# A change to a kernel

A Trainium2 kernel in raw Bass for eight cores. Each change is traced through the code before it is run; then its result is given, and at the end why.

## The inputs

From the reference program:

~~~python
kernel_name = 'mk_flamingo_gated_d1_seqx_r8_214b67'
~~~

The reference program's inputs, by name, type and shape, before any split over the cores:

~~~text
x: float32 [32, 64, 256]
ctx_2048: float32 [32, 64, 256]
g_xattn: float32 [1]
g_ffn: float32 [1]
L0_xattn_Wq: float32 [512, 64]
L0_xattn_Wkv: float32 [1024, 64]
L0_xattn_Wout: float32 [64, 512]
L0_xattn_bout: float32 [64]
L0_ffn_gate_w: float32 [8, 256]
L0_ffn_w1: float32 [8, 128, 256]
L0_ffn_w2: float32 [8, 256, 128]
L0_ffn_w3: float32 [8, 128, 256]
L0_ffn_ws1: float32 [128, 256]
L0_ffn_ws2: float32 [256, 128]
L0_ffn_ws3: float32 [128, 256]
~~~

## The kernel

This version passes the check below. Parts that the changes do not touch are left out, as marked.

~~~python
from contextlib import ExitStack
import numpy as np
import concourse.bass as bass
from concourse import mybir
F32 = mybir.dt.float32
F32R = mybir.dt.float32r
ALU = mybir.AluOpType
ACT = mybir.ActivationFunctionType
AX = mybir.AxisListType
CORES = 8
P = 128
B_ALL, C, N = 32, 64, 256
B = B_ALL // CORES
HEADS, DH = 8, 64
E_ROUTED, INTER = 8, 128
EXPERTS = E_ROUTED + 1
D = N
PAIRS = B // 2
TOK = B * C
JB = N // P
DB = D // P
EPS = 1e-5
LAG = 2
SECONDS_AFTER = {4: [0], 5: [1], 6: [2, 3], 7: [4], 8: [5, 6], 9: [7], 10: [8]}
SPLIT_AFTER = {4: [2], 5: [3, 4], 6: [5], 7: [6]}
ADDED_AFTER = {3: [0], 4: [1], 5: [2], 6: [3], 7: [4], 8: [5]}
LATE = EXPERTS - 2
EARLY = 4
BUSY = {"start": 18, "products": 3, "keys": 4, "weights": 0, "values": 0, "tokens": 4}
G_BUFS = LAG + 1
SPLIT_IN = {1: [0], 2: [1], 3: [2], 4: [3], 5: [4, 5], 6: [6], 7: []}
AT_ONCE = 1
W_COLS = 2 * DB * INTER + D
UC = C + 1
K_ID, K_SEL, K_EARLIER = 0, P, P + 2
K_GATE = K_EARLIER + E_ROUTED ** 2
K_BO = K_GATE + 2
K_ROUTE = K_BO + 1
K_COLS = K_ROUTE + DB * E_ROUTED
HALF = HEADS // 2
HALVES, DUOS = 2 * B, 4 * B
LAST = B - 1
TURNS = range(1, HALVES)
MAX_ROWS = C + 2
COLS = 64
GROUPS = [(0, 1, 2), (3, 4, 5), (6, 7)]
LAST_GROUPS = [(0, 1), (2, 3), (4,), (5,), (6,), (7,)]
NG = len(GROUPS)
LAST_BANKS = NG * LAST + len(LAST_GROUPS) - 2
RING_PAIRS = 3
def uses_in(n):
    scores, maxima, keys = -n % RING_PAIRS, (1 - n) % RING_PAIRS, (2 - n) % RING_PAIRS
    other = [("Y", 0, keys)] if n == HALVES - 3 else [("V", n // 2, keys)] if n % 2 == 0 else []
    if n == 1:
        uses = [("S", 2 * n + 3, maxima), ("G", n + 2, keys), ("P", 2 * n + 1, scores), ("M", n + 1, keys), ("S", 2 * n + 4, maxima)]
    else:
        uses = [("P", 2 * n, scores), ("G", n + 2, keys), ("S", 2 * n + 3, maxima), ("M", n + 1, scores if other else keys)]
        uses += [*other, ("S", 2 * n + 4, maxima), ("P", 2 * n + 1, scores)]
    if n == HALVES - 2:
        uses += [("X", 0, maxima)]
    many = {"P": DUOS, "S": 2 * HALVES, "G": HALVES, "V": B, "M": HALVES, "Y": 1, "X": 1}
    return [((use, i), pair) for use, i, pair in uses if i < many[use] and (use, i) not in HEAD]
HEAD = {("G", 0): 0, ("S", 0): 1, ("S", 1): 2, ("G", 1): 0, ("M", 0): 2, ("P", 0): 1, ("V", 0): 2, ("S", 2): 0, ("P", 1): 1,
        ("S", 3): 2, ("G", 2): 0, ("M", 1): 1, ("S", 4): 1, ("P", 2): 2}
PAIRS_USED = [*HEAD.items()] + [use for n in TURNS for use in uses_in(n)]
RING, PAIR_OF = [[used[k] for used in PAIRS_USED] for k in range(2)]
RING_AT = {use: n for n, use in enumerate(RING)}
EARLIER = [max((m for m in range(n) if PAIR_OF[m] == PAIR_OF[n]), default=None) for n in range(len(RING))]
def groups_of(b):
    return GROUPS if b < LAST else LAST_GROUPS
def group_of(b, h):
    grp = [h in heads for heads in groups_of(b)].index(True)
    return groups_of(b)[grp], NG * b + grp
def normed(m):
    return m + 1 if m < NG * LAST else NG * LAST + LAST_GROUPS[m - NG * LAST][-1] + 1
def shape_constants():
    k = np.zeros((P, K_GATE), np.float32)
    k[:, K_ID:K_ID + P] = np.eye(P)
    for p in range(2):
        k[[p, C + p], K_SEL + p] = 1
    k[:, K_EARLIER:K_GATE] = np.tri(E_ROUTED, k=-1).reshape(-1)
    return k
def need(eng, sem, value):
    if value > 0:
        eng.wait_ge(sem, value)
def build(nc, wqk, wvo, small, xc, xres, w_all, out):
    with ExitStack() as stack:
        def sb(name, shape, dt=F32):
            return stack.enter_context(nc.sbuf_tensor(name, shape, dt))
        def sem(name):
            return stack.enter_context(nc.semaphore(name))
# ... lines 92 to 135 left out
        xt = sb("xt", [P, DB, TOK])
        xth = sb("xth", [P, DB, TOK], F32R)
        xtl = sb("xtl", [P, DB, TOK], F32R)
        logit = sb("logit", [P, PAIRS, E_ROUTED])
        top = sb("top", [P, PAIRS])
# ... lines 141 to 153 left out
        ring_banks = stack.enter_context(nc.psum_tensor("ring_banks", [P, RING_PAIRS, 2, 512], F32))
        pa_banks = stack.enter_context(nc.psum_tensor("pa_banks", [P, 2, 512], F32))
        pa = [pa_banks[:, t, :] for t in range(2)]
        phu = [ring_banks[:, 2, 0, :], ring_banks[:, 2, 1, :], ring_banks[:, 0, 1, :], ring_banks[:, 1, 1, :]]
        def gate_of(e):
            return phu[e % len(phu)][:, 0:TOK]
        def up_of(e):
            return phu[(e + (e == EXPERTS - 1)) % len(phu)][:, TOK:2 * TOK]
        def by_tokens(e):
            return phu[e].rearrange("p (t m i) -> p t m i", t=PAIRS, i=INTER)
        def by_pairs(t):
            return t.rearrange("p (t i) -> p t i", t=PAIRS)
        def gate_and_up(e):
            return [by_tokens(e)[:, :, m, :] for m in range(2)] if e < EARLY else [by_pairs(gate_of(e)), by_pairs(up_of(e))]
        py = [pa, [ring_banks[:, q, 0, :] for q in range(2)]]
        def result_of(e, t):
            return (phu[2 + t] if e == LATE else py[t][min(e, LATE) % 2])[:, 0:D]
        mprod = ring_banks[:, 2, :, 0:HEADS // 4 * C].rearrange("p i (k c) -> p i k c", c=C)
        nprod = pa_banks[:, :, 0:HEADS // 2 * C].rearrange("p o (k c) -> p o k c", c=C)
        wvo_in, small_in, x0_in, c0_in, xc1_in, xc_in, xr_in = (sem(f"{n}_in") for n in ("wvo", "small", "x0", "c0", "xc1", "xc", "xr"))
        wqk_in = [sem(f"wqk_in{i}") for i in range(2)]
# ... lines 175 to 196 left out
        cl_done = sem("cl_done")
        ring_filled = sem("ring_filled")
        kh_done = sem("kh_done")
        kl_done = sem("kl_done")
# ... lines 201 to 216 left out
        tn_done = sem("tn_done")
        turn_filled = sem("turn_filled")
        xt_done = sem("xt_done")
        xth_done = sem("xth_done")
        xtl_done = sem("xtl_done")
        lg_done = sem("lg_done")
        hidden_turned = sem("hidden_turned")
# ... lines 224 to 239 left out
        ghi_done = sem("ghi_done")
        glo_done = sem("glo_done")
        glo_late = sem("glo_late")
        comb_done = sem("comb_done")
        y2_filled = [sem(f"y2_filled{t}") for t in range(PAIRS)]
        ys_done = sem("ys_done")
        y2_done = [sem(f"y2_done{t}") for t in range(PAIRS)]
        out_done = sem("out_done")
        def rows_of(g):
            return slice(C * g, C * g + C)
        def ring_of(use, i):
            return ring_banks[:, PAIR_OF[RING_AT[use, i]], :, :]
        def filled(eng, use, i):
            eng.wait_ge(ring_filled, RING_AT[use, i] + 1)
        def turned_rows(t):
            return (ring_of("X", t) if t < PAIRS - 1 else pa_banks)[:, 0:DB, 0:P]
        def by_duos(t):
            return t[:, :, :].rearrange("r (i p g) c -> r p i (g c)", p=2, g=2)
        def by_halves(t):
            return t.rearrange("r p (i g) c -> r p i (g c)", g=2)
        def w1_of(w, m, db):
            return w[:, (m * DB + db) * INTER:(m * DB + db + 1) * INTER]
        def w13_of(w, db):
            return w[:, 0:2 * DB * INTER].rearrange("p (m d i) -> p d m i", m=2, i=INTER)[:, db, :, :]
        def split_of(e):
            return (glo_early, e + 1) if e < EARLY else (glo_done, e - EARLY + 1) if e < LATE else (glo_late, e - LATE + 1)
        def w2_of(w):
            return w[:, 2 * DB * INTER:]
        def sums_bank(m):
            return ring_banks[:, m - LAST_BANKS, 0, :] if m >= LAST_BANKS else pa[m % 2]
        def group_units(t, heads):
            return t[:, 0:len(heads) * JB * UC].rearrange("p (k c) -> p k c", c=UC)
        def sums_of(t):
            return ring_banks[:, 0, 0, 0:N] if t == PAIRS - 1 else ring_of("Y", t)[:, 0, 0:N]
        def logits_of(t):
            return ring_banks[:, 1, 0, E_ROUTED * t:E_ROUTED * (t + 1)]
        ZEROS = 2 + 2
        block = stack.enter_context(nc.Block())
# ... lines 278 to 298 left out
        def _(pe):
            def keep_busy(times, banks):
                for _ in range(times):
                    pe.matmul(banks[0:1, 0, 0:N], zeros[:, :], zeros[:, :].broadcast_to([P, N]), start=True, stop=True)
            def key_projections(i):
                pe.wait_ge(wqk_in[i], 16)
                for k in range(2 * i, 2 * i + 2):
                    for odd in range(2):
                        rows = rows_of(odd)
                        mm = pe.matmul(mprod[rows, i, k - 2 * i, :], wqk_s[rows, k, 0:C], wqk_s[rows, k, C:2 * C], start=True, stop=True)
                mm.then_inc(mprod_done, 1)
            def value_projections():
                pe.wait_ge(wvo_in, 16)
                for k in range(HEADS // 2):
                    for to in range(2):
                        for odd in range(2):
                            rows = rows_of(odd)
                            mm = pe.matmul(nprod[rows_of(to), odd, k, :], wvo_s[rows, k, 0:C], wvo_s[rows, k, C:2 * C], start=True, stop=True)
                mm.then_inc(nprod_done, 1)
            order = iter(RING)
            def ring(use, i):
                if (use, i) not in RING_AT:
                    return
                assert next(order) == (use, i)
                turn = RING_AT[use, i]
                if EARLIER[turn] is not None:
                    last, j = RING[EARLIER[turn]]
                    pe.wait_ge(*{"P": (exp_done, j + 1), "S": (max_done, j + 1), "G": (kl_done, j + 1), "V": (u_done, j + 1),
                                 "M": (mi_done, j + 1), "Y": (res_done, j + 1), "X": (xt_done, j + 1)}[last])
                product = {"P": duo_scores, "S": hi_scores, "G": keys, "V": values, "M": max_rows, "Y": turn_sums, "X": turn_tokens}[use]
                product(ring_of(use, i), i).then_inc(ring_filled, 1)
            def keys(banks, m):
                b, i = divmod(m, 2)
                if m == 0:
# ... lines 333 to 344 left out
            def values(banks, b):
                if b == 0:
                    keep_busy(BUSY["weights"], banks)
                    pe.wait_ge(nl_done, 1)
                pe.wait_ge(cl_done, b + 1)
                for step, (rows_t, w) in enumerate(((ch, nh), (ch, nl), (cl, nh))):
                    for jb in range(JB):
                        rows = rows_of(jb)
                        mm = pe.matmul(banks[:, jb, :], rows_t[b][rows, P * jb:P * jb + P], w[rows, :, :].rearrange("r h c -> r (h c)"),
                                       start=(step == 0), stop=(step == 2))
                return mm
            def hi_scores(banks, s):
                m, ib = divmod(s, JB)
                b = m // 2
                if s == 0:
                    keep_busy(BUSY["keys"], banks)
                pe.wait_ge(kh_done, m + 1)
                pe.wait_ge(xh_done, b + 1)
# ... lines 363 to 368 left out
            def max_rows(banks, m):
                if m == 0:
                    keep_busy(BUSY["values"], banks)
                pe.wait_ge(max_done, JB * (m + 1))
                if m == 0:
                    pe.wait_ge(consts_done, 1)
                    pe.wait_ge(zero_done, ZEROS)
                for ib in range(JB):
                    for s in range(2):
                        rows = rows_of(s)
                        mm = pe.matmul(banks[0:MAX_ROWS, s, C * ib:C * ib + C], nmax[m % 2][rows, ib, 0:MAX_ROWS], ident_r[rows, C * s:C * s + C], start=True, stop=True)
                return mm
            def duo_products(banks, d):
                m, p = divmod(d, 2)
                b = m // 2
                pe.wait_ge(kl_done, m + 1)
                pe.wait_ge(xl_done, b + 1)
                for step, (w, moving) in enumerate(((kh, xh), (kl, xh), (kh, xl))):
                    for jb in range(JB):
                        for g in range(2):
                            rows = rows_of(g)
                            pe.matmul(banks[:, g, N * jb:N * jb + N], w[m % 3][rows, p, P * jb:P * jb + P], moving[b][rows, :],
                                      start=(step == 0 and jb == 0), stop=False)
            def duo_scores(banks, d):
                m, p = divmod(d, 2)
                if d not in (0, 2):
                    duo_products(banks, d)
                pe.wait_ge(mi_done, m + 1)
                if d == 0:
                    pe.wait_ge(sel_done, 1)
                for g in range(2):
                    rows = rows_of(g)
                    mm = pe.matmul(banks[:, g, :].rearrange("j (b i) -> j b i", i=N), sel[rows, p, :],
                                   mx[m % 2][rows, :].unsqueeze(1).broadcast_to([C, JB, N]), start=False, stop=True)
                return mm
            def weighted(d):
                if not 0 <= d < DUOS:
                    return
                b, k = divmod(d, 4)
                pe.wait_ge(exp_done, d + 1)
                if k == 0:
                    pe.wait_ge(u_done, b + 1)
                for g in range(2):
                    h = 2 * k + g
                    heads, m = group_of(b, h)
                    if h == heads[0] and 2 <= m < LAST_BANKS:
                        pe.wait_ge(norm_done, normed(m - 2))
                    units = group_units(sums_bank(m), heads)
                    for ib in range(JB):
                        for jb in range(JB):
                            for q in range(0, P, COLS):
                                mm = pe.matmul(units[q:q + COLS, JB * heads.index(h) + ib, :], ex[d % 4][:, g, jb, P * ib + q:P * ib + q + COLS], u[b % 2][:, jb, h, :],
                                               start=(jb == 0), stop=(jb == JB - 1))
                    mm.then_inc(av_filled, 1)
            def turn_sums(banks, t):
                pe.wait_ge(acc_done[0], t + 1)
                pe.wait_ge(*((norm_done, NG * LAST + HEADS) if t == PAIRS - 1 else (acc_done[1], t + 1)))
                for ib in range(JB):
                    mm = pe.transpose(sums_of(t)[:, P * ib:P * ib + P], acc[t][:, ib, :, :].rearrange("p b c -> p (b c)"), kst[:, K_ID:K_ID + P])
                return mm
            def turn_tokens(banks, t):
                for db in range(DB):
                    pe.wait_ge(tn_done, DB * t + db + 1)
                    mm = pe.transpose(turned_rows(t)[:, db, :], tn[:, t, P * db:P * db + P], kst[:, K_ID:K_ID + P])
                    if db < DB - 1:
                        mm.then_inc(turn_filled, 1)
                return mm
            def route(t):
                pe.wait_ge(xt_done, t + 1)
                for db in range(DB):
                    gate_t = kst[:, K_ROUTE + E_ROUTED * db:K_ROUTE + E_ROUTED * (db + 1)]
                    mm = pe.matmul(logits_of(t), xt[:, db, P * t:P * t + P], gate_t, start=(db == 0), stop=(db == DB - 1))
                return mm
            def hidden_by_tokens(e, t):
                cols, products = slice(P * t, P * t + P), by_tokens(e)[:, t, :, :]
                pe.wait_ge(wl_done, e + 1)
                for db in range(DB):
                    pe.wait_ge(xth_done, DB * t + db + 1)
                    pe.matmul(products, xth[:, db, cols], w13_of(w_hi[e], db), start=(db == 0), stop=False)
                    pe.matmul(products, xth[:, db, cols], w13_of(w_lo[e], db), start=False, stop=False)
                for db in range(DB):
                    pe.wait_ge(xtl_done, DB * t + db + 1)
                    mm = pe.matmul(products, xtl[:, db, cols], w13_of(w_hi[e], db), start=False, stop=(db == DB - 1))
                return mm
            def turn_hidden(e):
                pe.wait_ge(g_done, e + 1)
                for t in range(PAIRS):
                    mm = pe.transpose(phu[e][:, P * t:P * t + P], g[e % G_BUFS][:, P * t:P * t + P], kst[:, K_ID:K_ID + P])
                mm.then_inc(hidden_turned, 1)
            def first(e):
                pe.wait_ge(wl_done, e + 1)
                if e - len(phu) in range(EARLY):
                    pe.wait_ge(glo_early, e - len(phu) + 1)
                else:
                    need(pe, g_done, e - len(phu) + 1 + (e == EXPERTS - 1))
                for m, bank_ in enumerate((gate_of(e), up_of(e))):
                    for db in range(DB):
                        pe.matmul(bank_, w1_of(w_hi[e], m, db), xth[:, db, :], start=(db == 0), stop=False)
                        pe.matmul(bank_, w1_of(w_lo[e], m, db), xth[:, db, :], start=False, stop=False)
                    for db in range(DB):
                        mm = pe.matmul(bank_, w1_of(w_hi[e], m, db), xtl[:, db, :], start=False, stop=(db == DB - 1))
                    if e == EXPERTS - 1 and m == 0:
                        mm.then_inc(gate_filled, 1)
                mm.then_inc(hu_filled, 1)
            pe.wait_ge(nothing_done, 1)
            keep_busy(BUSY["start"], ring_of("G", 0))
            for i in range(2):
                key_projections(i)
            ring("G", 0)
            ring("S", 0)
            ring("S", 1)
            ring("G", 1)
            value_projections()
            pe.wait_ge(max_done, 1)
            duo_products(ring_of("P", 0), 0)
            ring("M", 0)
            ring("P", 0)
            ring("V", 0)
            ring("S", 2)
            ring("P", 1)
            ring("S", 3)
            ring("G", 2)
            weighted(0)
            ring("M", 1)
            pe.wait_ge(max_done, 4)
            duo_products(ring_of("P", 2), 2)
            ring("S", 4)
            ring("P", 2)
            for n in TURNS:
                if n > 1:
                    ring("P", 2 * n)
                if n == 1:
                    ring("S", 2 * n + 3)
                    weighted(1)
                    ring("G", n + 2)
                    ring("P", 2 * n + 1)
                    ring("M", n + 1)
                    ring("S", 2 * n + 4)
                    continue
                ring("G", n + 2)
                ring("S", 2 * n + 3)
                weighted(2 * n - 2)
                weighted(2 * n - 1)
                ring("M", n + 1)
                if n == HALVES - 3:
                    ring("Y", 0)
                if n % 2 == 0:
                    ring("V", n // 2)
                ring("S", 2 * n + 4)
                ring("P", 2 * n + 1)
                if n == HALVES - 2:
                    ring("X", 0)
            weighted(DUOS - 2)
            weighted(DUOS - 1)
            hidden_by_tokens(0, 0)
            turn_sums(None, PAIRS - 1).then_inc(ring_filled, 1)
            for e in range(1, EARLY):
                hidden_by_tokens(e, 0)
            route(0)
            keep_busy(BUSY["tokens"], pa_banks)
            turn_tokens(None, PAIRS - 1).then_inc(ring_filled, 1)
            def second(e):
                pe.wait_ge(*split_of(e))
                if e == 0:
                    pe.wait_ge(lg_done, 1)
                for t in range(PAIRS):
                    if e != LATE:
                        need(pe, (y2_done[0], ys_done)[t], min(e, LATE) - 1)
                    rows, y = slice(P * t, P * t + P), result_of(e, t)
                    pe.matmul(y, gh[e % G_BUFS][:, rows], w2_of(w_hi[e]), start=True, stop=False)
                    pe.matmul(y, gh[e % G_BUFS][:, rows], w2_of(w_lo[e]), start=False, stop=False)
                    mm = pe.matmul(y, gl[e % G_BUFS][:, rows], w2_of(w_hi[e]), start=False, stop=True)
                    mm.then_inc(y2_filled[t], 1)
            for e in range(EARLY):
                hidden_by_tokens(e, PAIRS - 1).then_inc(hu_filled, 1)
                if e == 0:
                    route(PAIRS - 1).then_inc(ring_filled, 1)
                if e >= LAG:
                    turn_hidden(e - LAG)
# ... lines 548 to 555 left out
        def _(act):
            def context_high(b):
                act.wait_ge(*((c0_in, 16) if b == 0 else (xc1_in, 16) if b == 1 else (xc_in, 16)))
                act.activation(ch[b][:, :], xc_s[:, b, 1, :], ACT.Copy).then_inc(ch_done, 1)
            def key_weights_high(i):
                act.wait_ge(mprod_done, i + 1)
                act.activation(mh[:, 2 * i:2 * i + 2, :], mprod[:, i, :, :], ACT.Copy).then_inc(mh_done, 1)
            def value_weights_high():
                act.wait_ge(nprod_done, 1)
                act.activation(by_duos(nh), by_halves(nprod), ACT.Copy).then_inc(nh_done, 1)
            def keys_high(m):
                if not 0 <= m < HALVES:
                    return
                filled(act, "G", m)
                act.activation(kh[m % 3][:, :, :], ring_of("G", m)[:, :, 0:N], ACT.Copy).then_inc(kh_done, 1)
            def max_in(m):
                if not 0 <= m < HALVES:
                    return
                filled(act, "M", m)
                if m < 2:
                    act.wait_ge(mz_done, m + 1)
                act.activation(mx[m % 2][0:MAX_ROWS, :].rearrange("r (b s i) -> r b s i", s=2, i=C),
                               ring_of("M", m)[0:MAX_ROWS, :, 0:JB * C].rearrange("r s (b i) -> r b s i", i=C), ACT.Copy).then_inc(mi_done, 1)
            def expo(d):
                if not 0 <= d < DUOS:
                    return
                filled(act, "P", d)
                need(act, av_filled, 2 * (d - 4) + 2)
                act.activation(ex[d % 4][:, :, :, :].rearrange("j g b i -> j g (b i)"), ring_of("P", d), ACT.Exp).then_inc(exp_done, 1)
            def values_out(b):
                if b >= B:
                    return
                filled(act, "V", b)
                need(act, av_filled, HEADS * (b - 1))
                act.activation(u[b % 2][:, :, :, 0:C], ring_of("V", b).rearrange("p b (h c) -> p b h c", c=C), ACT.Copy).then_inc(u_done, 1)
            def weights_high(e):
                act.wait_ge(w_in[e], 16)
                act.activation(w_hi[e][:, :], w_raw[e][:, :], ACT.Copy).then_inc(wh_done, 1)
            def turned_high(t):
                for db in range(DB):
                    if db < DB - 1:
                        act.wait_ge(turn_filled, (DB - 1) * t + db + 1)
                    elif t < PAIRS - 1:
                        filled(act, "X", t)
                    else:
                        act.wait_ge(ring_filled, len(RING) + 2)
                    act.activation(xth[:, db, P * t:P * t + P], turned_rows(t)[:, db, :], ACT.Copy).then_inc(xth_done, 1)
            def turned(t):
                act.wait_ge(xtl_done, DB * (t + 1))
                act.activation(xt[:, :, P * t:P * t + P], turned_rows(t), ACT.Copy).then_inc(xt_done, 1)
            act.dma_start(xc_s[:, 0, 0, :], xc[:, 0, 0, :]).then_inc(x0_in, 16)
            act.dma_start(xc_s[:, 0, 1, :], xc[:, 0, 1, :]).then_inc(c0_in, 16)
            key_weights_high(0)
            context_high(0)
            key_weights_high(1)
            keys_high(0)
            act.wait_ge(small_in, 16)
            act.activation(sel[:, :, :], kst[:, K_SEL:K_SEL + 2].unsqueeze(2).broadcast_to([P, 2, P]), ACT.Copy).then_inc(sel_done, 1)
            keys_high(1)
            value_weights_high()
            max_in(0)
            context_high(1)
            expo(0)
            values_out(0)
            expo(1)
            keys_high(2)
            max_in(1)
            act.activation(tg[:, :], kst[:, K_GATE:K_GATE + 2], ACT.Tanh).then_inc(tanh_done, 1)
            for n in TURNS:
                expo(2 * n)
                keys_high(n + 2)
                if n > 1:
                    for e in SPLIT_IN[n]:
                        weights_high(e)
                max_in(n + 1)
                if n % 2 == 0:
                    values_out(n // 2)
                if n % 2 and (n + 3) // 2 < B:
                    context_high((n + 3) // 2)
                expo(2 * n + 1)
                if n == 1:
                    weights_high(0)
                if n == HALVES - 2:
                    turned_high(0)
                    turned(0)
            for e in range(HALVES - 1, EXPERTS):
                weights_high(e)
            turned_high(PAIRS - 1)
            turned(PAIRS - 1)
            def tanh_half(e):
                act.wait_ge(*((hu_filled, e + 1) if e < EXPERTS - 1 else (gate_filled, 1)))
                need(act, hs_done, e - 1)
                act.activation(by_pairs(th[e % 2][:, :]), gate_and_up(e)[0], ACT.Tanh, scale=0.5).then_inc(th_done, 1)
            def hidden_high(e):
                act.wait_ge(*((hidden_turned, e + 1) if e < EARLY else (g_done, e + 1)))
                need(act, y2_filled[1], e - G_BUFS + 1)
                act.activation(gh[e % G_BUFS][:, :], phu[e][:, 0:TOK] if e < EARLY else g[e % G_BUFS][:, :], ACT.Copy).then_inc(ghi_done, 1)
            def result_out(e):
                act.wait_ge(y2_filled[1], e + 1)
                act.wait_ge(comb_done, 1)
                need(act, y2_done[1], e - 1)
                act.activation(ys[e % 2][:, :], result_of(e, 1), ACT.Copy, scale=comb[:, 1, e:e + 1]).then_inc(ys_done, 1)
            for e in range(EARLY):
                tanh_half(e)
# ... lines 660 to 677 left out
        def _(dve):
# ... lines 679 to 682 left out
            def stats(b):
                dve.wait_ge(*((x0_in, 16) if b == 0 else (xc1_in, 16) if b == 1 else (xc_in, 16)))
                dve.bn_stats(bn6[:, b, :], xc_s[:, b, 0, :]).then_inc(bn_done, 1)
            def aggregate(b):
                dve.wait_ge(bn_done, b + 1)
                dve.bn_aggr(mv[:, b, :], bn6[:, b, :]).then_inc(stats_done, 1)
            def norm_high(b):
                dve.wait_ge(rstd_done, min(b + 1, 3))
                dve.tensor_scalar(xh[b][:, :], xc_s[:, b, 0, :], mv[:, b, 0:1], rstd[:, b:b + 1], ALU.subtract, ALU.mult).then_inc(xh_done, 1)
            def norm_full(b):
                dve.tensor_scalar(xn[b][:, :], xc_s[:, b, 0, :], mv[:, b, 0:1], rstd[:, b:b + 1], ALU.subtract, ALU.mult).then_inc(xn_done, 1)
            def key_weights_low(i):
                dve.wait_ge(mh_done, i + 1)
                dve.tensor_tensor(ml[:, 2 * i:2 * i + 2, :], mprod[:, i, :, :], mh[:, 2 * i:2 * i + 2, :].bitcast(F32), ALU.subtract).then_inc(ml_done, 1)
            def value_weights_low():
                dve.wait_ge(nh_done, 1)
                dve.tensor_tensor(by_duos(nl), by_halves(nprod), by_duos(nh).bitcast(F32), ALU.subtract).then_inc(nl_done, 1)
            def keys_low(m):
                if not 0 <= m < HALVES:
                    return
                dve.wait_ge(kh_done, m + 1)
                dve.tensor_tensor(kl[m % 3][:, :, :], ring_of("G", m)[:, :, 0:N], kh[m % 3][:, :, :].bitcast(F32), ALU.subtract).then_inc(kl_done, 1)
            def maxima(s):
                if not 0 <= s < 2 * HALVES:
                    return
                m, ib = divmod(s, JB)
                filled(dve, "S", s)
                columns = nmax[m % 2][:, ib, :].rearrange("i (g c) -> i g c", c=C)[:, :, 0:2]
                dve.tensor_reduce(columns, ring_of("S", s).rearrange("i g (p j) -> i g p j", j=N), AX.X, ALU.max, negate=True).then_inc(max_done, 1)
            def denominators(b, grp):
                heads, m = groups_of(b)[grp], NG * b + grp
                dve.wait_ge(av_filled, HEADS * b + heads[-1] + 1)
                at = JB * heads[0]
                dve.reciprocal(rz[:, b, at:at + JB * len(heads)], group_units(sums_bank(m), heads)[:, :, C]).then_inc(rz_done, 1)
            def divide(b, grp):
                heads, m = GROUPS[grp], NG * b + grp
                dve.wait_ge(rz_done, m + 1)
                need(dve, acc_done[b % 2], b // 2)
                units, at = JB * len(heads), JB * heads[0]
                dve.tensor_tensor(o[b % 2].rearrange("p h b c -> p (h b) c")[:, at:at + units, :], group_units(sums_bank(m), heads)[:, :, 0:C],
                                  rz[:, b, at:at + units].unsqueeze(2).broadcast_to([P, units, C]), ALU.mult).then_inc(norm_done, 1)
            def divide_and_add(grp):
                heads, m = groups_of(LAST)[grp], NG * LAST + grp
                dve.wait_ge(rz_done, m + 1)
                for h in heads:
                    need(dve, norm_done, NG * LAST + h if h > 0 else 0)
                    for ib in range(JB):
                        unit, at = JB * heads.index(h) + ib, JB * h + ib
                        total, part, rest = acc[LAST // 2][:, ib, LAST % 2, :], group_units(sums_bank(m), heads)[:, unit, 0:C], rz[:, LAST, at:at + 1]
                        if h == 0:
                            ins = dve.tensor_scalar(total, part, rest, None, ALU.mult)
                        else:
                            ins = dve.scalar_tensor_tensor(out=total, in0=part, scalar=rest, in1=total, op0=ALU.mult, op1=ALU.add)
                    ins.then_inc(norm_done, 1)
            def normalized(d):
                if not 0 <= d < DUOS:
                    return
                b, k = divmod(d, 4)
                if b < LAST:
                    if k > 0:
                        denominators(b, k - 1)
                        divide(b, k - 1)
                else:
                    for grp, heads in enumerate(LAST_GROUPS):
                        if heads[-1] // 2 == k:
                            denominators(b, grp)
                            divide_and_add(grp)
            def residual(t):
                if t < PAIRS - 1:
                    filled(dve, "Y", t)
                else:
                    dve.wait_ge(ring_filled, len(RING) + 1)
                dve.wait_ge(xr_done, 1)
                dve.scalar_tensor_tensor(out=x1[:, t, :], in0=sums_of(t), scalar=tg[:, 0:1], in1=xr[:, t, :],
                                         op0=ALU.mult, op1=ALU.add).then_inc(res_done, 1)
                dve.wait_ge(res_done, t + 1)
                dve.bn_stats(bn6t[:, t, :], x1[:, t, :]).then_inc(bnt_done, 1)
                dve.wait_ge(bnt_done, t + 1)
                dve.bn_aggr(mvt[:, t, :], bn6t[:, t, :]).then_inc(statt_done, 1)
            def token_norm(t):
                dve.wait_ge(rstdt_done, t + 1)
                for db in range(DB):
                    cols = slice(P * db, P * db + P)
                    dve.tensor_scalar(tn[:, t, cols], x1[:, t, cols], mvt[:, t, 0:1], rstdt[:, t:t + 1], ALU.subtract, ALU.mult).then_inc(tn_done, 1)
            def turned_low(t):
                cols = slice(P * t, P * t + P)
                for db in range(DB):
                    dve.wait_ge(xth_done, DB * t + db + 1)
                    dve.tensor_tensor(xtl[:, db, cols], turned_rows(t)[:, db, :], xth[:, db, cols].bitcast(F32), ALU.subtract).then_inc(xtl_done, 1)
            def logits_out():
                dve.wait_ge(ring_filled, len(RING) + 3)
                dve.tensor_copy(logit[:, :, :].rearrange("p t e -> p (t e)"), ring_banks[:, 1, 0, 0:PAIRS * E_ROUTED]).then_inc(lg_done, 1)
            stats(0)
            aggregate(0)
            key_weights_low(0)
            dve.wait_ge(ch_done, 1)
            dve.tensor_tensor(cl[0][:, :], xc_s[:, 0, 1, :], ch[0][:, :].bitcast(F32), ALU.subtract).then_inc(cl_done, 1)
            key_weights_low(1)
            norm_high(0)
            norm_full(0)
            keys_low(0)
            maxima(0)
            maxima(1)
            value_weights_low()
            keys_low(1)
            stats(1)
            aggregate(1)
            maxima(2)
            norm_high(1)
            maxima(3)
            keys_low(2)
            maxima(4)
            for n in TURNS:
                maxima(2 * n + 3)
                keys_low(n + 2)
                if n == HALVES - 2:
                    token_norm(0)
                if n == 2:
                    norm_high(2)
                    norm_full(2)
                if n > 1:
                    normalized(2 * n - 2)
                normalized(2 * n - 1)
                if n == HALVES - 3:
                    residual(0)
                if n == HALVES - 2:
                    turned_low(0)
                maxima(2 * n + 4)
                if n == 1:
                    for b in range(2, B):
                        stats(b)
                    for b in range(2, B):
                        aggregate(b)
                if n == 3:
                    norm_high(B - 1)
                    norm_full(B - 1)
                if n == 4:
                    dve.wait_ge(tanh_done, 1)
                    dve.tensor_tensor(tgb[:, :], tg[:, 0:1], kst[:, K_BO:K_BO + 1], ALU.mult).then_inc(tg_done, 1)
                    dve.tensor_scalar(hgf[:, :], tg[:, 1:2], 0.5, None, ALU.mult).then_inc(tg_done, 1)
                    dve.wait_ge(tg_done, 2)
                    dve.tensor_copy(comb[:, :, 0], hgf[:, :].broadcast_to([P, PAIRS])).then_inc(tg_done, 1)
            normalized(DUOS - 2)
            normalized(DUOS - 1)
            residual(PAIRS - 1)
            token_norm(PAIRS - 1)
            turned_low(PAIRS - 1)
            def hidden_gate(e):
                dve.wait_ge(th_done, e + 1)
                dve.scalar_tensor_tensor(out=by_pairs(hs[e % 2][:, :]), in0=by_pairs(th[e % 2][:, :]), scalar=1.0, in1=gate_and_up(e)[0],
                                         op0=ALU.add, op1=ALU.mult).then_inc(hs_done, 1)
            def hidden_up(e):
                dve.wait_ge(hs_done, e + 1)
                if e == EXPERTS - 1:
                    dve.wait_ge(hu_filled, e + 1)
                if e >= G_BUFS:
                    dve.wait_ge(*split_of(e - G_BUFS))
                dve.tensor_tensor(by_pairs(g[e % G_BUFS][:, :]), by_pairs(hs[e % 2][:, :]), gate_and_up(e)[1], ALU.mult).then_inc(g_done, 1)
            def hidden_low_early(e):
                dve.wait_ge(ghi_done, e + 1)
                dve.tensor_tensor(gl[e % G_BUFS][:, :], phu[e][:, 0:TOK], gh[e % G_BUFS][:, :].bitcast(F32), ALU.subtract).then_inc(glo_early, 1)
            def add_expert(e, t):
                dve.wait_ge(y2_filled[t], e + 1)
                need(dve, y2_done[t], e)
                dve.scalar_tensor_tensor(out=x1[:, t, :], in0=result_of(e, t), scalar=comb[:, t, e:e + 1], in1=x1[:, t, :],
                                         op0=ALU.mult, op1=ALU.add).then_inc(y2_done[t], 1)
            def over_experts(t):
                return t[:, :].unsqueeze(2).broadcast_to([P, PAIRS, E_ROUTED])
            def hidden_low_late(e):
                dve.wait_ge(ghi_done, e + 1)
                dve.tensor_tensor(gl[e % G_BUFS][:, :], g[e % G_BUFS][:, :], gh[e % G_BUFS][:, :].bitcast(F32), ALU.subtract).then_inc(glo_late, 1)
            hidden_gate(0)
            hidden_up(0)
# ... lines 856 to 862 left out
            dve.wait_ge(top_done, 1)
            dve.tensor_tensor(left[:, :, :], logit[:, :, :], over_experts(top), ALU.subtract).then_inc(left_done, 1)
            dve.tensor_tensor(beats[:, :, :, :], others, own, ALU.is_gt).then_inc(beats_done, 1)
            hidden_gate(1)
# ... lines 867 to 905 left out
        def _(pool):
# ... lines 907 to 912 left out
            def rstd_of(bs, at):
                pool.wait_ge(stats_done, bs.stop)
                pool.tensor_tensor(ve[:, bs], mv[:, bs, 1], eps[:, bs], ALU.add).then_inc(ve_done, 1)
                pool.wait_ge(ve_done, at + 2)
                pool.tensor_tensor(rstd[:, bs], ve[:, bs], minus_half[:, bs], ALU.pow).then_inc(rstd_done, 1)
            def context_low(b):
                pool.wait_ge(ch_done, b + 1)
                pool.tensor_tensor(cl[b][:, :], xc_s[:, b, 1, :], ch[b][:, :].bitcast(F32), ALU.subtract).then_inc(cl_done, 1)
            def x_low(b):
                pool.wait_ge(xn_done, b + 1)
                pool.wait_ge(xh_done, b + 1)
                pool.tensor_tensor(xl[b][:, :], xn[b][:, :], xh[b][:, :].bitcast(F32), ALU.subtract).then_inc(xl_done, 1)
            def weights_low(e):
                pool.wait_ge(wh_done, e + 1)
                pool.tensor_tensor(w_lo[e][:, :], w_raw[e][:, :], w_hi[e][:, :].bitcast(F32), ALU.subtract).then_inc(wl_done, 1)
            def add_first_heads(b):
                pool.wait_ge(norm_done, NG * b + 2)
                s = o[b % 2].rearrange("p h b c -> p h (b c)")
                pool.tensor_tensor(s[:, 0:3, :], s[:, 0:3, :], s[:, 3:6, :], ALU.add).then_inc(add_done, 1)
                pool.wait_ge(add_done, 2 * b + 1)
                pool.tensor_tensor(s[:, 0, :], s[:, 0, :], s[:, 2, :], ALU.add).then_inc(add_done, 1)
            def add_last_heads(b):
                pool.wait_ge(norm_done, NG * (b + 1))
                pool.wait_ge(add_done, 2 * (b + 1))
                pool.tensor_tensor(o[b % 2][:, 0:2, :, :], o[b % 2][:, 0:2, :, :], o[b % 2][:, HEADS - 2:HEADS, :, :], ALU.add).then_inc(two_done, 1)
                pool.wait_ge(two_done, b + 1)
                pool.tensor_tensor(acc[b // 2][:, :, b % 2, :], o[b % 2][:, 0, :, :], o[b % 2][:, 1, :, :], ALU.add).then_inc(acc_done[b % 2], 1)
            def residual_x():
                pool.wait_ge(xr_in, 16)
                pool.wait_ge(tg_done, 1)
                pool.tensor_tensor(xr[:, :, :].rearrange("p t d -> p (t d)"), xr[:, :, :].rearrange("p t d -> p (t d)"),
                                   tgb[:, :].broadcast_to([P, PAIRS * D]), ALU.add).then_inc(xr_done, 1)
            def token_rstd(t):
                pool.wait_ge(statt_done, t + 1)
                pool.tensor_tensor(vet[:, t:t + 1], mvt[:, t, 1:2], eps[:, 0:1], ALU.add).then_inc(vet_done, 1)
                pool.wait_ge(vet_done, t + 1)
                pool.tensor_tensor(rstdt[:, t:t + 1], vet[:, t:t + 1], minus_half[:, 0:1], ALU.pow).then_inc(rstdt_done, 1)
# ... lines 950 to 952 left out
            x_low(0)
            context_low(1)
            rstd_of(slice(1, 2), 2)
            pool.wait_ge(rstd_done, 2)
            pool.tensor_scalar(xn[1][:, :], xc_s[:, 1, 0, :], mv[:, 1, 0:1], rstd[:, 1:2], ALU.subtract, ALU.mult).then_inc(xn_done, 1)
            x_low(1)
            for n in TURNS:
                if n == 5:
                    residual_x()
                if n % 2 and (n + 3) // 2 < B:
                    context_low((n + 3) // 2)
                if n % 2 == 0 and n // 2 + 1 < B:
                    x_low(n // 2 + 1)
                if n == 1:
                    rstd_of(slice(2, B), 3)
                for e in SPLIT_IN[n][:1]:
                    weights_low(e)
                if n % 2 == 0:
                    add_first_heads(n // 2 - 1)
                    add_last_heads(n // 2 - 1)
                if n == HALVES - 3:
                    token_rstd(0)
                for e in SPLIT_IN[n][1:]:
                    weights_low(e)
            weights_low(LATE)
            weights_low(EXPERTS - 1)
            token_rstd(PAIRS - 1)
            def hidden_low(e):
                pool.wait_ge(ghi_done, e + 1)
                need(pool, y2_filled[1], e - G_BUFS + 1)
                pool.tensor_tensor(gl[e % G_BUFS][:, :], g[e % G_BUFS][:, :], gh[e % G_BUFS][:, :].bitcast(F32), ALU.subtract).then_inc(glo_done, 1)
            def add_result(e):
                pool.wait_ge(ys_done, e + 1)
                need(pool, y2_done[1], e)
                pool.tensor_tensor(x1[:, 1, :], x1[:, 1, :], ys[e % 2][:, :], ALU.add).then_inc(y2_done[1], 1)
            for e in range(EARLY, EXPERTS - 1):
                add_result(e - EARLY)
                if e < LATE:
                    hidden_low(e)
            for e in range(EXPERTS - 1 - EARLY, EXPERTS - 1):
                add_result(e)
def kernel(**inputs):
    from concourse import bacc
    from concourse.bass_utils import run_bass_kernel_spmd
    def get(name):
        return np.ascontiguousarray(inputs[name])
    def by_pairs(w):
        return w.reshape(HEADS // 2, P, C).transpose(1, 0, 2)
# ... lines 1001 to 1009 left out
    shared = {
        "wqk": np.concatenate([wk, by_pairs(wq)], axis=2), "wvo": np.concatenate([wv, wo_t], axis=2),
        "small": np.concatenate([shape_constants(), np.tile(gates, (P, 1)), np.concatenate([bout, bout])[:, None], gate_t], axis=1),
# ... lines 1013 to 1015 left out
    def of_core(core):
        xs, cs = (t[B * core:B * core + B].transpose(1, 0, 2) for t in (x, ctx))
        rows = np.stack([xs, cs], axis=2)
        tokens = x[B * core:B * core + B].reshape(PAIRS, P, N).transpose(1, 0, 2)
        own = {"xc": np.concatenate([rows, rows]), "xres": tokens}
        return {f"in_{k}": np.ascontiguousarray(a) for k, a in (shared | own).items()}
# ... lines 1022 to 1024 left out
    args = [nc.dram_tensor(f"in_{k}", arrays[0][f"in_{k}"].shape, F32, kind="ExternalInput").ap() for k in names]
    out = nc.dram_tensor("out", (P, PAIRS, N), F32, kind="ExternalOutput").ap()
# ... lines 1027 to 1030 left out
~~~

## The check

Each version is built for the chip and then run in the instruction-level simulator with its race detector on. The run must end, and the outputs must be finite and agree with the reference within bounds. A version can fail by a data race, a semaphore race, a deadlock, NaN or inf, wrong values, a read of memory that it has not written, or a refusal by the build. The simulator fills memory that was never written with NaN and refuses most reads of bytes that still belong to an earlier tile.

## Change 1, to the kernel above

~~~diff
--- before.py
+++ after.py
@@ -50,14 +50,14 @@
 RING_PAIRS = 3
 def uses_in(n):
     scores, maxima, keys = -n % RING_PAIRS, (1 - n) % RING_PAIRS, (2 - n) % RING_PAIRS
-    other = [("Y", 0, keys)] if n == HALVES - 3 else [("V", n // 2, keys)] if n % 2 == 0 else []
+    other = [("V", (n + 1) // 2, keys)] if n % 2 else [("Y", 0, keys)] if n == HALVES - 2 else []
     if n == 1:
-        uses = [("S", 2 * n + 3, maxima), ("G", n + 2, keys), ("P", 2 * n + 1, scores), ("M", n + 1, keys), ("S", 2 * n + 4, maxima)]
+        uses = [("S", 2 * n + 3, maxima), ("G", n + 2, keys), ("P", 2 * n + 1, scores), *other, ("S", 2 * n + 4, maxima), ("M", n + 1, scores)]
+    elif n == HALVES - 1:
+        uses = [("P", 2 * n, scores), ("X", 0, maxima), ("P", 2 * n + 1, scores)]
     else:
-        uses = [("P", 2 * n, scores), ("G", n + 2, keys), ("S", 2 * n + 3, maxima), ("M", n + 1, scores if other else keys)]
+        uses = [("P", 2 * n, scores), ("G", n + 2, keys), ("S", 2 * n + 3, maxima), ("M", n + 1, maxima if n == HALVES - 2 else scores if other else keys)]
         uses += [*other, ("S", 2 * n + 4, maxima), ("P", 2 * n + 1, scores)]
-    if n == HALVES - 2:
-        uses += [("X", 0, maxima)]
     many = {"P": DUOS, "S": 2 * HALVES, "G": HALVES, "V": B, "M": HALVES, "Y": 1, "X": 1}
     return [((use, i), pair) for use, i, pair in uses if i < many[use] and (use, i) not in HEAD]
 HEAD = {("G", 0): 0, ("S", 0): 1, ("S", 1): 2, ("G", 1): 0, ("M", 0): 2, ("P", 0): 1, ("V", 0): 2, ("S", 2): 0, ("P", 1): 1,
@@ -252,7 +252,7 @@
         def filled(eng, use, i):
             eng.wait_ge(ring_filled, RING_AT[use, i] + 1)
         def turned_rows(t):
-            return (ring_of("X", t) if t < PAIRS - 1 else pa_banks)[:, 0:DB, 0:P]
+            return ring_banks[:, 0, 1, 0:D].rearrange("p (d i) -> p d i", i=P) if t < PAIRS - 1 else pa_banks[:, 0:DB, 0:P]
         def by_duos(t):
             return t[:, :, :].rearrange("r (i p g) c -> r p i (g c)", p=2, g=2)
         def by_halves(t):
@@ -442,6 +442,8 @@
             def hidden_by_tokens(e, t):
                 cols, products = slice(P * t, P * t + P), by_tokens(e)[:, t, :, :]
                 pe.wait_ge(wl_done, e + 1)
+                if e == 2 and t < PAIRS - 1:
+                    pe.wait_ge(xt_done, 1)
                 for db in range(DB):
                     pe.wait_ge(xth_done, DB * t + db + 1)
                     pe.matmul(products, xth[:, db, cols], w13_of(w_hi[e], db), start=(db == 0), stop=False)
@@ -502,22 +504,25 @@
                     weighted(1)
                     ring("G", n + 2)
                     ring("P", 2 * n + 1)
+                    ring("V", 1)
+                    ring("S", 2 * n + 4)
+                    weighted(2)
                     ring("M", n + 1)
-                    ring("S", 2 * n + 4)
                     continue
                 ring("G", n + 2)
                 ring("S", 2 * n + 3)
-                weighted(2 * n - 2)
                 weighted(2 * n - 1)
+                if n < HALVES - 1:
+                    weighted(2 * n)
                 ring("M", n + 1)
-                if n == HALVES - 3:
+                if n % 2:
+                    ring("V", (n + 1) // 2)
+                if n == HALVES - 2:
                     ring("Y", 0)
-                if n % 2 == 0:
-                    ring("V", n // 2)
+                if n == HALVES - 1:
+                    ring("X", 0)
                 ring("S", 2 * n + 4)
                 ring("P", 2 * n + 1)
-                if n == HALVES - 2:
-                    ring("X", 0)
             weighted(DUOS - 2)
             weighted(DUOS - 1)
             hidden_by_tokens(0, 0)
@@ -592,13 +597,12 @@
                 act.wait_ge(w_in[e], 16)
                 act.activation(w_hi[e][:, :], w_raw[e][:, :], ACT.Copy).then_inc(wh_done, 1)
             def turned_high(t):
+                if t < PAIRS - 1:
+                    filled(act, "X", t)
+                    act.activation(xth[:, :, P * t:P * t + P], turned_rows(t), ACT.Copy).then_inc(xth_done, DB)
+                    return
                 for db in range(DB):
-                    if db < DB - 1:
-                        act.wait_ge(turn_filled, (DB - 1) * t + db + 1)
-                    elif t < PAIRS - 1:
-                        filled(act, "X", t)
-                    else:
-                        act.wait_ge(ring_filled, len(RING) + 2)
+                    act.wait_ge(*((turn_filled, (DB - 1) * t + db + 1) if db < DB - 1 else (ring_filled, len(RING) + 2)))
                     act.activation(xth[:, db, P * t:P * t + P], turned_rows(t)[:, db, :], ACT.Copy).then_inc(xth_done, 1)
             def turned(t):
                 act.wait_ge(xtl_done, DB * (t + 1))
@@ -624,20 +628,23 @@
             for n in TURNS:
                 expo(2 * n)
                 keys_high(n + 2)
-                if n > 1:
-                    for e in SPLIT_IN[n]:
-                        weights_high(e)
-                max_in(n + 1)
-                if n % 2 == 0:
-                    values_out(n // 2)
                 if n % 2 and (n + 3) // 2 < B:
                     context_high((n + 3) // 2)
+                if n == 1:
+                    expo(2 * n + 1)
+                    values_out(1)
+                    max_in(n + 1)
+                    weights_high(0)
+                    continue
+                for e in SPLIT_IN[n]:
+                    weights_high(e)
+                max_in(n + 1)
+                if n % 2:
+                    values_out((n + 1) // 2)
+                if n == HALVES - 1:
+                    turned_high(0)
                 expo(2 * n + 1)
-                if n == 1:
-                    weights_high(0)
-                if n == HALVES - 2:
-                    turned_high(0)
-                    turned(0)
+            turned(0)
             for e in range(HALVES - 1, EXPERTS):
                 weights_high(e)
             turned_high(PAIRS - 1)
@@ -766,6 +773,10 @@
                     dve.tensor_scalar(tn[:, t, cols], x1[:, t, cols], mvt[:, t, 0:1], rstdt[:, t:t + 1], ALU.subtract, ALU.mult).then_inc(tn_done, 1)
             def turned_low(t):
                 cols = slice(P * t, P * t + P)
+                if t < PAIRS - 1:
+                    dve.wait_ge(xth_done, DB * (t + 1))
+                    dve.tensor_tensor(xtl[:, :, cols], turned_rows(t), xth[:, :, cols].bitcast(F32), ALU.subtract).then_inc(xtl_done, DB)
+                    return
                 for db in range(DB):
                     dve.wait_ge(xth_done, DB * t + db + 1)
                     dve.tensor_tensor(xtl[:, db, cols], turned_rows(t)[:, db, :], xth[:, db, cols].bitcast(F32), ALU.subtract).then_inc(xtl_done, 1)
@@ -795,24 +806,28 @@
             for n in TURNS:
                 maxima(2 * n + 3)
                 keys_low(n + 2)
-                if n == HALVES - 2:
-                    token_norm(0)
-                if n == 2:
-                    norm_high(2)
-                    norm_full(2)
-                if n > 1:
-                    normalized(2 * n - 2)
-                normalized(2 * n - 1)
-                if n == HALVES - 3:
-                    residual(0)
-                if n == HALVES - 2:
-                    turned_low(0)
-                maxima(2 * n + 4)
                 if n == 1:
+                    normalized(1)
+                    maxima(2 * n + 4)
+                    normalized(2)
                     for b in range(2, B):
                         stats(b)
                     for b in range(2, B):
                         aggregate(b)
+                    continue
+                if n == 2:
+                    norm_high(2)
+                    norm_full(2)
+                if n == HALVES - 1:
+                    token_norm(0)
+                normalized(2 * n - 1)
+                if n == HALVES - 2:
+                    residual(0)
+                if n < HALVES - 1:
+                    normalized(2 * n)
+                if n == HALVES - 1:
+                    turned_low(0)
+                maxima(2 * n + 4)
                 if n == 3:
                     norm_high(B - 1)
                     norm_full(B - 1)
@@ -965,15 +980,15 @@
                     x_low(n // 2 + 1)
                 if n == 1:
                     rstd_of(slice(2, B), 3)
-                for e in SPLIT_IN[n][:1]:
+                if n == HALVES - 2:
+                    add_last_heads(n // 2 - 1)
+                    token_rstd(0)
+                for e in SPLIT_IN[n]:
                     weights_low(e)
-                if n % 2 == 0:
-                    add_first_heads(n // 2 - 1)
+                if n % 2 and n < HALVES - 1:
+                    add_first_heads(n // 2)
+                if n % 2 == 0 and n < HALVES - 2:
                     add_last_heads(n // 2 - 1)
-                if n == HALVES - 3:
-                    token_rstd(0)
-                for e in SPLIT_IN[n][1:]:
-                    weights_low(e)
             weights_low(LATE)
             weights_low(EXPERTS - 1)
             token_rstd(PAIRS - 1)
~~~

### Trace

1. The hunks in order.
- `uses_in`: V moves to odd turns, Y to n=6, X to n=7; M's bank pair changes in some turns.
- `turned_rows(0)`: now 256 columns of bank (0,1), where (q,i) is pair q, bank i.
- `hidden_by_tokens`: e=2, t=0 gains a wait on `xt_done` 1.
- PE loop: new places for V, Y, X and `weighted`.
- ACT `turned_high(0)`: one copy, `xth_done` +2.
- ACT loop: new order, `turned(0)` after the loop.
- DVE `turned_low(0)`: one op, `xtl_done` +2.
- DVE loop: `token_norm(0)`, `residual(0)` and `normalized` move.
- Pool loop: `add_first_heads`, `add_last_heads` and `token_rstd` move.

2. Ring list. Does `assert next(order) == (use, i)` hold? HEAD and the code before the loop are unchanged. By hand:
- n=1: S5@0 G3@1 P3@2 V1@1 S6@0 M2@2
- n=2: P4@1 G4@0 S7@2 M3@0 S8@2 P5@1
- n=3: P6@0 G5@2 S9@1 M4@0 V2@2 S10@1 P7@0
- n=4: P8@2 G6@1 S11@0 M5@1 S12@0 P9@2
- n=5: P10@1 G7@0 S13@2 M6@1 V3@0 S14@2 P11@1
- n=6: P12@0 S15@1 M7@1 Y0@2 P13@0
- n=7: P14@2 X0@0 P15@2

PE issues exactly this. In n=1 it is S5, G3, P3, V1, S6, M2. In n=7 `ring("V", 4)`, `ring("M", 8)` and `ring("S", 18)` return at `not in RING_AT`. Every listed use is issued.

3. Turn 1, each bank wait against its producer.
- S5 waits `kl_done` 3 (keys_low(2), before the loop).
- G3 waits `max_done` 5 (maxima(4), also before).
- P3 waits `exp_done` 3, met by `expo(2)`, first on ACT.
- V1 waits `kl_done` 4. ACT runs keys_high(3) next and DVE keys_low(3) after maxima(5). `cl_done` 2 comes from `context_low(1)` before Pool's loop.
- S6 waits `max_done` 6.
- `weighted(2)` waits `exp_done` 3.
- M2 waits `exp_done` 4. ACT has `expo(3)` before `max_in(2)`, so no cycle.

DVE's `normalized(1)` wants `av_filled` 3 and `normalized(2)` wants 6, from weighted(1) and weighted(2). Maxima(6) stands between them, and S6 precedes weighted(2) on PE. No wait points forward.

4. Middle turns.
- n=2: P4 waits `u_done` 2 (values_out(1), turn 1). G4 waits `max_done` 7. S7 waits `mi_done` 3. weighted(3) opens m=2 with `norm_done` 1. weighted(4) opens m=3 with `norm_done` 2, supplied by normalized(2), and wants `exp_done` 5 and `u_done` 2. M3 waits `kl_done` 5.
- n=3: P6 waits `mi_done` 4. weighted(5) wants `norm_done` 3 from normalized(3). M4 waits `exp_done` 7, V2 `kl_done` 6, and P7 `mi_done` 5; ACT has max_in(4), then values_out(2), then expo(7).
- n=4: P8 waits `u_done` 3; weighted(8), m=6, wants `norm_done` 5 from normalized(6).
- n=5: G7 waits `max_done` 13, V3 `kl_done` 8, P11 `mi_done` 7.

Each producer is in an earlier turn or ahead of its dependent in the same one.

5. Are the SBUF slots safe now that weighted runs a half turn earlier and V differently? `values_out(2)` writes u[0] after `av_filled` 8, the end of batch 0; `values_out(3)` waits 16, supplied by weighted(7) in n=4. `expo(d)` waits for weighted(d-4). kh[0] is rewritten at G3, after P0 and P1 on PE; matmuls complete in program order, as the Trainium skill's TensorE page states. mx[0] is rewritten after M2, behind P0 and P1. nmax[0] is rewritten by S8, behind M2; moving M2 after S6 is harmless because S6 writes nmax[1].

6. Inputs for batches 2 and 3. DVE does stats and aggregate before the `continue`; Pool's `rstd_of(slice(2, B), 3)` waits `stats_done` 4 and comes before any weight wait. norm_high(2) in n=2 gets `rstd_done` 3, before S8 needs `xh_done` 3. `context_high(2)` and `context_high(3)` run in n=1 and n=3, ahead of G4 and G6. The body of `keys` is partly left out, so its exact wait is not claimed.

7. Pool sums. Calls become first(0) n=1, last(0) n=2, first(1) n=3, last(1) n=4, first(2) n=5, last(2) n=6: all three pairs, in order. Their `norm_done` values 2, 3, 5, 6, 8, 9 come from normalized(2), (3), (6), (7), (10), (11). `divide(2, 0)` in n=5 waits `acc_done[0]` 1 from n=2, so o[0] is not overwritten early.

8. Y chain. Y0 waits `max_done` 15 on its bank and both `acc_done` at 1, met by n=4. DVE in n=6 runs maxima(15), normalized(11), residual(0), normalized(12). `xr_done` comes in Pool's n=5 and needs `tg_done` 1 from DVE's n=4. Pool n=6 does last(2), then token_rstd(0) on `statt_done` 1; the former needs `norm_done` 9, given before residual. This closes without a cycle.

9. Last turn. P14 waits `res_done` 1 and `mi_done` 8. weighted(13), m=10, waits `norm_done` 9. X0 waits `exp_done` 14 and `tn_done` 1, 2; DVE puts token_norm(0) ahead of normalized(13). ACT does expo(14), turned_high(0), expo(15), while PE issues X0 before P15. DVE's turned_low(0) waits `xth_done` 2. weighted(14) wants norm values 11 (m=11) and 13 (m=12), given by normalized(12) and normalized(13).

10. X's bank. `turned_rows(0)` is hard-coded to pair 0, matching X0@0. Both transposes land in one bank. ACT reads only after `filled(act, "X", t)`, which follows the second transpose; DVE waits `xth_done` 2, ACT's second read `xtl_done` 2. So no two engines meet there. weighted(15) uses (0,0) and (1,0) for m=13, 14: other banks, whose last readers are covered by `exp_done` 14 and `mi_done` 8. But phu[2] is (0,1), the same bank as X. Could hidden e=2 overwrite it while ACT's `turned(0)` still reads? `pe.wait_ge(xt_done, 1)` stops that. phu[0] and phu[1] are behind `exp_done` 16, and phu[3] is behind `mi_done` 8.

11. Operands and counts. The rearranged slice is [P,2,128], matching xth, xtl and xt slices. The DVE subtract has one PSUM and one SBUF input, which is legal. `turn_filled` rises by 1 for t=0, and t=1 waits 2, still right. `xth_done` waits 1 and 2 are met by the single +2 written after both halves; t=1 continues at 3, 4. Is +2 legal on a compute instruction? The Trainium skill's opening page says compute semaphores increment "by 1", stated against DMA's 16; whether a larger one is refused is not shown. This remains the unclosed risk.

12. After the loop: ACT's `turned(0)` needs only turned_low(0), done in DVE's n=7, so e=2 cannot hang. `turn_sums` waits `norm_done` 17 = 9+8 and `acc_done[0]` 2, given by last(2). `divide_and_add` is printed with its waits, and its heads keep their order.

13. Weighing: no fault follows from the printed lines. The riskiest new access is hidden product e=2 over X's bank (0,1), closed by the `xt_done` wait; second is the +2 increment. The version is expected to pass.

Verdict before the run: it passes the check (chance of passing: 90 in 100).

### Result

The version passed the check. It also gave the right result on a Trainium2 chip.

## Why change 1 passed

A near version failed with a data race:

~~~text
PsumBankConflict: PSUM bank conflict (core 0): Activation READ(ring_banks) and the earlier PE WRITE(ring_banks) both use PSUM bank 1, partitions 0-31, and nothing orders them: the earlier instruction is PE instruction #623 and engine Activation is only synchronized with PE instructions through #622.
Prior Instruction I-906 :  PE Matmult wait:S[tn_done]>=2 out=[dt.float32@ring_banks_set+640:[[3072, 128], [1, 128]]] in=[dt.float32@kst_set:[[213, 128], [1, 128]], dt.float32@tn_set+128:[[512, 128], [1, 128]]] start_tensor_calc=True stop_tensor_calc=True is_transpose=True tile_size=(128, 128) tile_position=(0, 0)  update:S[ring_filled]++1
[cut]
~~~

From that version to this one:

~~~diff
--- before.py
+++ after.py
@@ -57,5 +57,5 @@
         uses = [("P", 2 * n, scores), ("X", 0, maxima), ("P", 2 * n + 1, scores)]
     else:
-        uses = [("P", 2 * n, scores), ("G", n + 2, keys), ("S", 2 * n + 3, maxima), ("M", n + 1, scores if other else keys)]
+        uses = [("P", 2 * n, scores), ("G", n + 2, keys), ("S", 2 * n + 3, maxima), ("M", n + 1, maxima if n == HALVES - 2 else scores if other else keys)]
         uses += [*other, ("S", 2 * n + 4, maxima), ("P", 2 * n + 1, scores)]
     many = {"P": DUOS, "S": 2 * HALVES, "G": HALVES, "V": B, "M": HALVES, "Y": 1, "X": 1}
@@ -598,11 +598,10 @@
                 act.activation(w_hi[e][:, :], w_raw[e][:, :], ACT.Copy).then_inc(wh_done, 1)
             def turned_high(t):
+                if t < PAIRS - 1:
+                    filled(act, "X", t)
+                    act.activation(xth[:, :, P * t:P * t + P], turned_rows(t), ACT.Copy).then_inc(xth_done, DB)
+                    return
                 for db in range(DB):
-                    if db < DB - 1:
-                        act.wait_ge(turn_filled, (DB - 1) * t + db + 1)
-                    elif t < PAIRS - 1:
-                        filled(act, "X", t)
-                    else:
-                        act.wait_ge(ring_filled, len(RING) + 2)
+                    act.wait_ge(*((turn_filled, (DB - 1) * t + db + 1) if db < DB - 1 else (ring_filled, len(RING) + 2)))
                     act.activation(xth[:, db, P * t:P * t + P], turned_rows(t)[:, db, :], ACT.Copy).then_inc(xth_done, 1)
             def turned(t):
@@ -775,4 +774,8 @@
             def turned_low(t):
                 cols = slice(P * t, P * t + P)
+                if t < PAIRS - 1:
+                    dve.wait_ge(xth_done, DB * (t + 1))
+                    dve.tensor_tensor(xtl[:, :, cols], turned_rows(t), xth[:, :, cols].bitcast(F32), ALU.subtract).then_inc(xtl_done, DB)
+                    return
                 for db in range(DB):
                     dve.wait_ge(xth_done, DB * t + db + 1)
~~~

The change puts both turned halves of tokens 0 in one PSUM bank: `turned_rows(0)` is now `ring_banks[:, 0, 1, 0:D]`. Before, `ring_of("X", t)[:, 0:DB, 0:P]` gave each half its own bank, so a reader of half 0 never met the transpose into half 1.

The near version kept the reading by halves. ACT waited `turn_filled` 1, raised after the first transpose, and read half 0. The message names the other party: the second transpose, out at offset 640 = 512 + 128, waiting `tn_done` 2 and updating `ring_filled`. It is PE #623, and ACT was ordered only through #622, likely the first transpose. Both use bank 1.

This version's `filled(act, "X", t)` waits for that `ring_filled` update before one copy of both halves, raising `xth_done` by `DB`. DVE then waits `xth_done` 2 before its single subtract. The near version's DVE half 0 needed only `xth_done` 1 while ACT could be reading half 1 of the same bank; that pair is likely a second conflict, not run separately. ACT's later `turned(0)` waits `xtl_done` 2, and hidden e=2 waits `xt_done` 1 before overwriting the bank.

The rule is the Trainium skill's PSUM page: two engines may not use one bank × quadrant at once, disjoint columns included. The message applies it.

The trace in hindsight. The deciding step was 10. It saw that "Both transposes land in one bank" and closed PE against ACT with `filled(act, "X", t)`, ACT against DVE with `xth_done` 2 and `xtl_done` 2, and hidden e=2 with `xt_done` 1. The ring order, bank waits and `norm_done` values recount as written. 

Step 11 left open whether a compute instruction may raise a semaphore by 2; this build, the simulator and the chip accepted it here. Step 6 touched the left-out body of `keys` and claimed no exact wait from it.

To carry over. When a change moves pieces that had a PSUM bank each into one bank × quadrant, recheck every per-piece wait: each reader must wait for the last write there, or each later write for that reader's read, and of two reads there by different engines the later must wait for the earlier.
